# A change to a kernel

A Trainium2 kernel in Tile for eight cores. Each change is traced through the code before it is run; then its result is given, and at the end why.

## The inputs

From the reference program:

~~~python
kernel_name = 'mk_adaln_d1_jaxref_r4_1bcd97'
~~~

The reference program's inputs, by name, type and shape, before any split over the cores:

~~~text
L0_attn_x: bfloat16 [4, 1024, 256]
L0_attn_Wq_w: bfloat16 [256, 256]
L0_attn_Wq_b: bfloat16 [256]
L0_attn_Wk_w: bfloat16 [256, 256]
L0_attn_Wk_b: bfloat16 [256]
L0_attn_Wv_w: bfloat16 [256, 256]
L0_attn_Wv_b: bfloat16 [256]
L0_attn_Wo_w: bfloat16 [256, 256]
L0_attn_Wo_b: bfloat16 [256]
L0_ffn_cond: bfloat16 [4, 1024, 128]
L0_ffn_mask: bfloat16 [4, 1024]
L0_ffn_W_shared: bfloat16 [256, 256]
L0_ffn_W_expert: bfloat16 [256, 256]
L0_ffn_W_gate: bfloat16 [256, 7]
L0_ffn_bias: bfloat16 [256]
L0_c: bfloat16 [4, 256]
L0_wmod: bfloat16 [256, 1536]
~~~

## The kernel

This version passes the check below.

~~~python
from concourse import bass, mybir
from contextlib import ExitStack
BF = mybir.dt.bfloat16
F32 = mybir.dt.float32
U32 = mybir.dt.uint32
ALU = mybir.AluOpType
ACT = mybir.ActivationFunctionType
AX = mybir.AxisListType
ET = mybir.EngineType
def input_shard_spec():
    return {
        "L0_attn_x": (("core_a", "core_b"), None, None),
        "L0_c": (("core_a", "core_b"), None),
    }
def kernel(tc, ins, outs):
    nc = tc.nc
    x = ins["L0_attn_x"]
    out = outs[0]
    D, T, NT, H, S = 256, 1024, 4, 16, 16
    mm = nc.tensor.matmul
    hp = nc.gpsimd.partition_id() % 2
    h = nc.sync.partition_id() % 2
    with ExitStack() as ctx:
        cst = ctx.enter_context(tc.sbuf_pool(name="cst", bufs=1))
        wk = ctx.enter_context(tc.sbuf_pool(name="wk", bufs=2))
        pP = ctx.enter_context(tc.sbuf_pool(name="pP", bufs=6))
        xs = cst.tile([128, 8, D], BF, name="xs")
        rows = cst.tile([10, 128], BF, name="rows")
        w_nat = {n: cst.tile([128, 2, D], BF, name="n" + n) for n in ("q", "k", "v", "o", "s", "e")}
        wmod = cst.tile([128, 2, 6 * D], BF, name="wmod")
        xo = cst.tile([128, NT, D], BF, name="xo")
        W = {"q": ins["L0_attn_Wq_w"], "k": ins["L0_attn_Wk_w"], "v": ins["L0_attn_Wv_w"],
             "o": ins["L0_attn_Wo_w"], "s": ins["L0_ffn_W_shared"], "e": ins["L0_ffn_W_expert"]}
        xv = x[:].rearrange("o (j p) d -> p (o j) d", p=128)
        wmv = ins["L0_wmod"][:].rearrange("(c p) e -> p c e", p=128)
        bias_src = [ins["L0_c"][:].rearrange("o (r f) -> (o r) f", r=2)] + [
            ins[n][:].rearrange("(r f) -> r f", r=2)
            for n in ("L0_attn_Wq_b", "L0_attn_Wv_b", "L0_attn_Wo_b", "L0_ffn_bias")]
        CC, BQ, BV, BO, FB = 0, 2, 4, 6, 8
        def ldw(eng, n):
            eng.dma_start(out=w_nat[n][:], in_=W[n][:].rearrange("(c p) d -> p c d", p=128))
        def ldr(eng, k):
            eng.dma_start(out=rows[2 * k:2 * k + 2, :], in_=bias_src[k])
        nc.sync.dma_start(out=xs[:, 0:2, :], in_=xv[:, 0:2, :])
        ldr(nc.scalar, 0)
        nc.sync.dma_start(out=xs[:, 2:4, :], in_=xv[:, 2:4, :])
        nc.scalar.dma_start(out=wmod[:, :, 0:512], in_=wmv[:, :, 0:512])
        ldw(nc.sync, "q")
        ldw(nc.sync, "k")
        ldr(nc.sync, 1)
        ldw(nc.sync, "v")
        nc.sync.dma_start(out=xs[:, 4:8, :], in_=xv[:, 4:8, :])
        for k in range(2, 5):
            ldr(nc.sync, k)
        nc.sync.dma_start(out=wmod[:, :, 512:1536], in_=wmv[:, :, 512:1536])
        ldw(nc.sync, "o")
        ldw(nc.sync, "s")
        ldw(nc.sync, "e")
        xov = x[:].rearrange("o (t p h) d -> p (o t) h d", p=128, h=2)
        nc.sync.dma_start(out=xo[:].rearrange("p t (h d) -> p t h d", h=1), in_=xov[:, :, bass.ds(h, 1), :])
        zero = cst.tile([128, 512], BF, name="zero")
        nc.vector.memset(zero[:].bitcast(U32), 0)
        ident = cst.tile([128, 128], BF, name="ident")
        nc.vector.memset(ident[:], 0.0)
        eoe = cst.tile([128, 3, 64], BF, name="eoe")
        nc.vector.memset(eoe[:], 0.0)
        hm8 = cst.tile([128, 8], BF, name="hm8")
        nc.vector.memset(hm8[:], 1.0)
        mhalf = cst.tile([128, 2], F32, name="mhalf")
        nc.vector.memset(mhalf[:], -0.5)
        sd = cst.tile([128, 1], F32, name="sd")
        epsc = cst.tile([128, 1], F32, name="epsc")
        nc.vector.memset(epsc[:], 1e-5)
        mfull = cst.tile([128, 65], BF, name="mfull")
        nc.vector.memset(mfull[:], 1.0)
        vaug = [cst.tile([128, 2, H, S + 1], BF, name=f"vaug{t}") for t in range(NT)]
        for t in range(NT):
            nc.vector.memset(vaug[t][:, :, :, S:S + 1], 1.0)
        ones = cst.tile([128, 128], BF, name="ones")
        nc.vector.memset(ones[:], 1.0)
        nc.gpsimd.affine_select(out=ident[:], in_=ident[:], compare_op=ALU.not_equal, fill=1.0, base=0,
                                pattern=[[-1, 128]], channel_multiplier=1)
        nc.gpsimd.affine_select(out=eoe[:, 0:2, :], in_=eoe[:, 0:2, :], compare_op=ALU.not_equal, fill=1.0,
                                base=0, pattern=[[-1, 2], [-2, 64]], channel_multiplier=1)
        nc.gpsimd.affine_select(out=hm8[:], in_=hm8[:], compare_op=ALU.is_ge, fill=0.0, base=0,
                                pattern=[[-16, 8]], channel_multiplier=1)
        nc.gpsimd.affine_select(out=hm8[:], in_=hm8[:], compare_op=ALU.is_ge, fill=0.0, base=15,
                                pattern=[[16, 8]], channel_multiplier=-1)
        swap = cst.tile([128, 128], BF, name="swap")
        pL = [cst.tile([128, H, 128], BF, name=f"pL{t}") for t in range(NT)]
        for t in range(2):
            nc.vector.memset(pL[t][:].bitcast(U32)[:, :, 32:64], 0)
        perm = cst.tile([128, 128], BF, name="perm")
        mask = cst.tile([128, 64], BF, name="mask")
        hm = cst.tile([128, 8, 128], BF, name="hm")
        hT = [[cst.tile([128, 256], BF, name=f"hT{t}{k}") for k in range(2)] for t in range(NT)]
        kT = [cst.tile([128, 2, 256], BF, name=f"kT{t}") for t in range(NT)]
        qP = [[cst.tile([128, 8, 128], BF, name=f"qP{t}{e}") for e in range(2)] for t in range(NT)]
        wT = {n: cst.tile([128, 2, D], BF, name="t" + n) for n in ("q", "k", "v", "o", "f", "f0")}
        modA = cst.tile([128, 4], F32, name="modA")
        mod = cst.tile([128, 8], F32, name="mod")
        SA, CA, GA, SB, CB, GB = 0, 2, 0, 2, 4, 6
        flat = "p a b -> p (a b)"
        def bn(src, st, mv, i):
            nc.vector.bn_stats(out=st[:, i, :], in_=src)
            nc.vector.bn_aggr(out=mv[:, i, :], in_=st[:, i, :])
        def rstd(mv, n):
            ve = wk.tile([128, 2], F32, name="ve")
            nc.gpsimd.tensor_scalar(out=ve[:, 0:n], in0=mv[:, 0:n, 1], scalar1=1e-5, scalar2=0.0, op0=ALU.add, op1=ALU.add)
            rs = wk.tile([128, 2], F32, name="rs")
            nc.gpsimd.tensor_tensor(out=rs[:, 0:n], in0=ve[:, 0:n], in1=mhalf[:, 0:n], op=ALU.pow)
            return rs
        xh = [None] * NT
        lnst = [(cst.tile([128, 2, 6], F32, name=f"st{t}"), cst.tile([128, 2, 2], F32, name=f"mv{t}")) for t in range(NT)]
        def norm_bn(t, i):
            bn(xs[:, 2 * t + 1 - i, :], lnst[t][0], lnst[t][1], i)
        def norm_rs(t):
            xh[t] = rstd(lnst[t][1], 2)
        def norm_bns(t, i):
            nc.vector.bn_stats(out=lnst[t][0][:, i, :], in_=xs[:, 2 * t + 1 - i, :])
        def norm_fin(t):
            st, mv = lnst[t]
            for i in range(2):
                nc.vector.bn_aggr(out=mv[:, i, :], in_=st[:, i, :])
            norm_rs(t)
        def norm_stats(t):
            st, mv = lnst[t]
            for i in range(2):
                nc.vector.bn_stats(out=st[:, i, :], in_=xs[:, 2 * t + 1 - i, :])
            for i in range(2):
                nc.vector.bn_aggr(out=mv[:, i, :], in_=st[:, i, :])
            norm_rs(t)
        def normalize(t):
            mv, rs = lnst[t][1], xh[t]
            xh[t] = cst.tile([128, 2, D], BF, name=f"xh{t}")
            for i in range(2):
                nc.vector.tensor_scalar(out=xh[t][:, i, :], in0=xs[:, 2 * t + 1 - i, :], scalar1=mv[:, i, 0:1],
                                        scalar2=rs[:, i:i + 1], op0=ALU.subtract, op1=ALU.mult)
        def wtrans(p, src):
            for dc in range(2):
                for ec in range(2):
                    mm(p[:, dc * 256 + ec * 128: dc * 256 + ec * 128 + 128],
                       lhsT=src[:, ec, dc * 128:(dc + 1) * 128], rhs=ident[:], start=True, stop=True)
        def tposeT(t, ps):
            for kc in range(2):
                for i in range(2):
                    mm(ps[kc][:, i * 128: i * 128 + 128], lhsT=xh[t][:, i, kc * 128:(kc + 1) * 128], rhs=perm[:],
                       start=True, stop=True)
        def proj_k(t, p):
            for et in range(2):
                for kc in range(2):
                    mm(p[:, et * 256:(et + 1) * 256], lhsT=wT["k"][:, kc, et * 128:(et + 1) * 128],
                       rhs=hT[t][kc][:], start=(kc == 0), stop=(kc == 1))
        def proj_q(t, p):
            for et in range(2):
                for kc in range(2):
                    mm(p[:, et * 128:(et + 1) * 128], lhsT=wT["q"][:, kc, et * 128:(et + 1) * 128],
                       rhs=hT[t][kc][:].rearrange("p (j n) -> p j n", n=128)[:, :, 0:64], start=(kc == 0), stop=(kc == 1))
        def proj_v(t, p):
            for i in range(2):
                for kc in range(2):
                    mm(p[:, i * 256:(i + 1) * 256], lhsT=hT[t][kc][:, i * 128:(i + 1) * 128],
                       rhs=wT["v"][:, kc, :], start=(kc == 0), stop=(kc == 1))
        def evac_h(t, ps, kc, act=False):
            dst, src = hT[t][kc][:], ps[kc][:, 0:256]
            if act:
                nc.scalar.activation(dst, src, ACT.Identity, scale=modA[:, CA + kc:CA + kc + 1],
                                     bias=modA[:, SA + kc:SA + kc + 1])
            else:
                nc.vector.tensor_scalar(out=dst, in0=src, scalar1=modA[:, CA + kc:CA + kc + 1],
                                        scalar2=modA[:, SA + kc:SA + kc + 1], op0=ALU.mult, op1=ALU.add)
        def evac_k(t, p, act=False):
            (nc.scalar.copy if act else nc.vector.tensor_copy)(kT[t][:].rearrange(flat), p[:])
        def evac_v(t, p, act=False):
            (nc.scalar.copy if act else nc.vector.tensor_copy)(
                vaug[t][:, :, :, 0:S], p[:].rearrange("p (j h s) -> p j h s", j=2, h=H))
        qb = [cst.tile([128, 2, 128], BF, name=f"qb{t}") for t in range(NT)]
        def evac_q(t, p):
            nc.vector.tensor_tensor(out=qb[t][:], in0=p[:, 0:256].rearrange("p (e n) -> p e n", e=2),
                                    in1=cols[:, BQ:BQ + 2].unsqueeze(2).broadcast_to([128, 2, 128]), op=ALU.add)
        def expand(t, et):
            nc.vector.tensor_tensor(out=qP[t][et][:], in0=qb[t][:, et, :].unsqueeze(1).broadcast_to([128, 8, 128]),
                                    in1=hm[:], op=ALU.mult)
        def expand_pool(t, et):
            for hd in range(8):
                nc.gpsimd.tensor_scalar(out=qP[t][et][:, hd, :], in0=qb[t][:, et, :], scalar1=hmf[:, hd:hd + 1],
                                        scalar2=0.0, op0=ALU.mult, op1=ALU.add)
        banks = []
        for t in range(NT):
            full = [(t, "F", c, g) for c in range(2 * t) for g in range(4)]
            n = 8 if t == NT - 1 else len(full)
            banks += full[:n] + [(t, "E", 2 * t + 1, g) for g in range(4)] + [(t, "L", 2 * t, g) for g in range(2)] + full[n:]
        units, i = [], 0
        while i < len(banks):
            n = min((2, 2, 1)[len(units) % 3], len(banks) - i)
            units.append(banks[i:i + n])
            i += n
        NU = len(units)
        first_of, last_of = {}, {}
        for b in banks:
            first_of.setdefault(b[0], b)
            last_of[b[0]] = b
        def bank_et(b):
            return b[3] if b[1] == "L" else b[3] // 2
        def qk(u, st):
            for n, (t, kind, c, g) in enumerate(u):
                kc = slice((c % 2) * 128, (c % 2) * 128 + 128)
                if kind == "L":
                    et, rhs = g, qP[t][g][:, :, 0:64]
                else:
                    et, rhs = g // 2, qP[t][g // 2][:, 4 * (g % 2):4 * (g % 2) + 4, :]
                mm(st[:, n, :], lhsT=kT[c // 2][:, et, kc], rhs=rhs, start=True, stop=True)
        def runs(u):
            r, n = [], 0
            while n < len(u):
                m = n + 1
                while m < len(u) and (u[m][1] == "L") == (u[n][1] == "L"):
                    m += 1
                r.append((n, m))
                n = m
            return r
        def expo(u, st, pt):
            for n, m in runs(u):
                t, kind, c, g = u[n]
                if kind == "L":
                    nc.scalar.activation(pL[t][:, 8 * g:8 * g + 8 * (m - n), 0:64],
                                         st[:, n:m, :].rearrange("p n (h c) -> p (n h) c", c=64), ACT.Exp, scale=1.0 / 16.0)
                else:
                    nc.scalar.activation(pt[:, 4 * n:4 * m, :].rearrange(flat), st[:, n:m, :].rearrange(flat), ACT.Exp,
                                         scale=1.0 / 16.0)
        def masks(u, pt, eng):
            for n, (t, kind, c, g) in enumerate(u):
                if kind == "E" and (n == 0 or u[n - 1][1] != "E"):
                    m = 2 if len(u) > n + 1 and u[n + 1][1] == "E" else 1
                    v, k = pt[:, 4 * n:4 * n + 4 * m, 64:128], 4 * m
                elif kind == "L" and (n == 0 or u[n - 1][1] != "L"):
                    m = 2 if len(u) > n + 1 and u[n + 1][1] == "L" else 1
                    v, k = pL[t][:, 8 * g:8 * g + 8 * m, 0:64], 8 * m
                else:
                    continue
                eng.tensor_tensor(out=v, in0=v, in1=mask[:].unsqueeze(1).broadcast_to([128, k, 64]), op=ALU.mult)
        def pvb(b, n, pt):
            t, kind, c, g = b
            heads = range(8 * g, 8 * g + 8) if kind == "L" else range(4 * g, 4 * g + 4)
            for a, hd in enumerate(heads):
                lw = pL[t][:, hd, :] if kind == "L" else pt[:, 4 * n + a, :]
                mm(obank[:, hd * 17:(hd + 1) * 17], lhsT=lw, rhs=vaug[c // 2][:, c % 2, hd, :],
                   start=(b == first_of[t] and a == 0), stop=(b == last_of[t] and hd == heads[-1]), skip_group_check=True)
        rowR = cst.tile([128, 2, D], BF, name="rowR")
        rowF = cst.tile([128, 2, D], F32, name="rowF")
        fin = [cst.tile([128, D], BF, name=f"fin{t}") for t in range(NT)]
        every = [cst.tile([128, 8, D], BF, name=f"every{t}") for t in range(NT)]
        def modulate_mm(p, lo, hi):
            for m in range(lo, hi):
                for kc in range(2):
                    mm(p[:, m - lo:m - lo + 1], lhsT=wmod[:, kc, m * 128:(m + 1) * 128], rhs=sil[:, kc:kc + 1],
                       start=(kc == 0), stop=(kc == 1))
        def modulate(p, dst, lo, hi):
            modulate_mm(p, lo, hi)
            nc.vector.tensor_scalar(out=dst[:], in0=p[:, 0:hi - lo], scalar1=0.5, scalar2=None, op0=ALU.mult)
        wog = cst.tile([128, 2, D], BF, name="wog")
        wfg = cst.tile([128, 2, D], BF, name="wfg")
        wse = cst.tile([128, 2, D], F32, name="wse")
        bb = cst.tile([128, 4], F32, name="bb")
        rep = cst.tile([128, 4, 128], BF, name="rep")
        dg = cst.tile([128, 4, 128], BF, name="dg")
        tl = {}
        per_t = lambda n, shape, dt: [cst.tile(shape, dt, name=f"{n}{t}") for t in range(NT)]
        ri_all = cst.tile([128, NT, H], F32, name="ri_all")
        ri = [ri_all[:, t, :] for t in range(NT)]
        SAFE = 1e25
        okc = cst.tile([128, NT, H], F32, name="okc")
        oks = cst.tile([128, 2], BF, name="oks")
        okall = cst.tile([128, 8, 2], BF, name="okall")
        flag = cst.tile([1, 2], U32, name="flag")
        fsum = cst.tile([1, 2], F32, name="fsum")
        on = per_t("on", [128, D], BF)
        oT = per_t("oT", [128, 2, 128], BF)
        st2 = per_t("lst", [128, 6], F32)
        mv2 = per_t("lmv", [128, 2], F32)
        ve2 = per_t("lve", [128, 1], F32)
        rs2 = per_t("lrs", [128, 1], F32)
        h2 = per_t("h2", [128, D], BF)
        hT2 = per_t("hTT", [128, 2, 128], BF)
        xb = per_t("xb", [128, D], F32)
        x1 = per_t("x1", [128, D], F32)
        x1b = per_t("x1b", [128, D], F32)
        sgn = cst.tile([128, 2, 2], F32, name="sgn")
        def transpose2(p, src, idm):
            for c in range(2):
                mm(p[:, c * 128:(c + 1) * 128], lhsT=src[:, c * 128:(c + 1) * 128], rhs=idm[:], start=True, stop=True)
        def proj(p, act, w):
            for c in range(2):
                mm(p[:, 0:256], lhsT=act[:, c, :], rhs=w[:, c, :], start=(c == 0), stop=(c == 1))
        def wo(t, p):
            x = p[:, 0:256]
            mm(x, lhsT=ident[:], rhs=xo[:, t, :], start=True, stop=False, skip_group_check=True)
            mm(x, lhsT=ones[:], rhs=rowR[:, 0, :], start=False, stop=False, skip_group_check=True)
            for c in range(2):
                mm(x, lhsT=oT[t][:, c, :], rhs=wT["o"][:, c, :], start=False, stop=(c == 1), skip_group_check=True)
        def ffn(t, p):
            x = p[:, 0:256]
            mm(x, lhsT=ones[:], rhs=rowR[:, 1, :], start=False, stop=False, skip_group_check=True)
            for c in range(2):
                mm(x, lhsT=hT2[t][:, c, :], rhs=wT["f"][:, c, :], start=False, stop=(c == 1), skip_group_check=True)
        def rowsum(p):
            for k, w in ((0, "o"), (1, "f0")):
                o = p[:, k * 256:(k + 1) * 256]
                mm(o, lhsT=ones[:], rhs=dg[:, 2 * k:2 * k + 2, :].rearrange(flat), start=True, stop=False)
                for kc in range(2):
                    mm(o, lhsT=rep[:, 2 * k + kc, :], rhs=wT[w][:, kc, :], start=False, stop=(kc == 1))
        def send(t):
            cc.remote_dma_broadcast_einops(every[t][:], fin[t][:], remote_sem=cc.sems[t], repeat="R p f -> S p R f")
            cc.wait_inc(cc.sems[t], 16, acquire=[every[t][:]])
            store(t, every[t])
        nmask = cst.tile([128, 2, 128], BF, name="nmask")
        mx = cst.tile([128, 2], F32, name="mx")
        pS = cst.tile([128, T], BF, name="pS")
        pST = cst.tile([128, 8, 128], BF, name="pST")
        every2 = cst.tile([128, 8, D], BF, name="again")
        def store(t, src):
            nc.sync.dma_start(out=out[:].rearrange("b (t p h) e -> t p b (h e)", p=128, h=2)[t],
                              in_=src[:].rearrange("p (b h) e -> p b (h e)", h=2))
        def row_sums_ok():
            nc.vector.tensor_scalar(out=okc[:], in0=ri_all[:], scalar1=1.0 / SAFE, scalar2=SAFE, op0=ALU.max, op1=ALU.min)
            nc.vector.tensor_tensor(out=okc[:], in0=okc[:], in1=ri_all[:], op=ALU.is_equal)
            nc.vector.tensor_reduce(out=oks[:], in_=okc[:].rearrange("p t h -> p (t h)").unsqueeze(1).broadcast_to([128, 2, NT * H]),
                                    axis=AX.X, op=ALU.min)
            cc.remote_dma_broadcast_einops(okall[:], oks[:], remote_sem=cc.sems[NT], repeat="R p f -> S p R f")
            cc.wait_inc(cc.sems[NT], 16, acquire=[okall[:]])
        def read_flag(p):
            mm(p[0:1, 0:16], lhsT=ones[:, 0:1], rhs=okall[:].rearrange(flat), start=True, stop=True)
            nc.vector.tensor_reduce(out=fsum[:, 0:1], in_=p[0:1, 0:16], axis=AX.X, op=ALU.add)
            nc.vector.tensor_scalar(out=flag[:, 0:1], in0=fsum[:, 0:1], scalar1=2047.5, scalar2=None, op0=ALU.is_lt)
            return nc.values_load(flag[0:1, 0:1], min_val=0, max_val=1)
        def tail_plain(t, m0, m1):
            ov = obank[:, 0:272].rearrange("p (h s) -> p h s", s=17)
            nc.vector.reciprocal(ri[t], ov[:, :, 16])
            nc.vector.tensor_tensor(out=on[t][:].rearrange("p (h s) -> p h s", s=16), in0=ov[:, :, 0:16],
                                    in1=ri[t].unsqueeze(2).broadcast_to([128, H, 16]), op=ALU.mult)
            transpose2(m0, on[t], swap)
            nc.vector.tensor_copy(oT[t][:].rearrange(flat), m0[:, 0:256])
            wo(t, m1)
            bn(m1[:, 0:256], st2[t][:].unsqueeze(1), mv2[t][:].unsqueeze(1), 0)
            nc.scalar.activation(sd[:], mv2[t][:, 1:2], ACT.Sqrt, bias=epsc[:])
            nc.vector.reciprocal(rs2[t][:], sd[:])
            nc.vector.tensor_scalar(out=h2[t][:], in0=m1[:, 0:256], scalar1=mv2[t][:, 0:1], scalar2=rs2[t][:],
                                    op0=ALU.subtract, op1=ALU.mult)
            transpose2(m0, h2[t], ident)
            nc.vector.tensor_copy(hT2[t][:].rearrange(flat), m0[:, 0:256])
            ffn(t, m1)
            nc.vector.tensor_copy(fin[t][:], m1[:, 0:256])
        def redo():
            m0, m1 = mbank
            v = nc.vector
            BIG = 1e38
            v.memset(nmask[:], 0.0)
            v.memset(nmask[:, 0, 64:128], -BIG)
            for j in range(2):
                v.tensor_scalar(out=nmask[:, j, 64 * j:64 * j + 64], in0=mask[:], scalar1=-1.0, scalar2=BIG, op0=ALU.add, op1=ALU.mult)
            sc = sbuf[0][:].rearrange("p a b -> p (a b)")
            tr = sbuf[1][:].rearrange("p a b -> p (a b)")
            for t in range(NT):
                n = 256 * (t + 1)
                for hd in range(H):
                    et = hd // 8
                    for c in range(t + 1):
                        mm(sc[:, c * 256:(c + 1) * 256], lhsT=qP[t][et][:, hd % 8, :], rhs=kT[c][:, et, :], start=True, stop=(c < t),
                           skip_group_check=True)
                    for j in range(2):
                        mm(sc[:, n - 256 + j * 128:n - 128 + j * 128], lhsT=nmask[:, j, :], rhs=ident[:], start=False, stop=True,
                           skip_group_check=True)
                    v.tensor_reduce(out=mx[:, 0:1], in_=sc[:, 0:n], axis=AX.X, op=ALU.max)
                    v.tensor_scalar(out=mx[:, 1:2], in0=mx[:, 0:1], scalar1=-1.0 / 16.0, scalar2=None, op0=ALU.mult)
                    nc.scalar.activation(pS[:, 0:n], sc[:, 0:n], ACT.Exp, bias=mx[:, 1:2], scale=1.0 / 16.0)
                    for j in range(2 * (t + 1)):
                        mm(tr[:, j * 128:(j + 1) * 128], lhsT=pS[:, j * 128:(j + 1) * 128], rhs=ident[:], start=True, stop=True)
                    v.tensor_copy(pST[:].rearrange(flat)[:, 0:n], tr[:, 0:n])
                    for j in range(2 * (t + 1)):
                        mm(obank[:, hd * 17:(hd + 1) * 17], lhsT=pST[:, j, :], rhs=vaug[j // 2][:, j % 2, hd, :],
                           start=(hd == 0 and j == 0), stop=(hd == H - 1 and j == 2 * t + 1), skip_group_check=True)
                tail_plain(t, m0, m1)
                cc.remote_dma_broadcast_einops(every2[:], fin[t][:], remote_sem=cc.sems[NT + 1 + t], repeat="R p f -> S p R f")
                cc.wait_inc(cc.sems[NT + 1 + t], 16, acquire=[every2[:]])
                store(t, every2)
        with tc.collective(replica_groups=[list(range(8))], shared_outs=[e[:] for e in every] + [okall[:], every2[:]], sems=2 * NT + 1) as cc, \
                tc.manual_schedule(engines={ET.PE, ET.Activation, ET.DVE, ET.Pool}):
            nc.gpsimd.tensor_copy(eoe[:, 2, :], eoe[:, 0, :])
            nc.gpsimd.tensor_copy(perm[:], eoe[:].rearrange("p a b -> p (a b)")[:, bass.ds(hp * 64, 128)])
            psA = tc.psum_pool(name="psA", bufs=1)
            with psA as pool0:
                A = [pool0.tile([128, 512], F32, name=f"A{k}") for k in range(8)]
                def warm(n, w=512):
                    for _ in range(n):
                        mm(A[7][:, 0:w], lhsT=zero[:, 0:128], rhs=zero[:, 0:w], start=True, stop=True)
                warm(5)
                cols = cst.tile([128, 4], F32, name="cols")
                cols2 = cst.tile([128, 6], F32, name="cols2")
                hmf = cst.tile([128, 8], F32, name="hmf")
                th = cst.tile([128, 2], F32, name="th")
                sil = cst.tile([128, 2], BF, name="sil")
                pc = A[6]
                mm(pc[:, 0:2], lhsT=rows[0:2, :], rhs=ident[0:2, 0:2], start=True, stop=True)
                nc.scalar.activation(th[:], pc[:, 0:2], ACT.Tanh, scale=0.5)
                nc.scalar.copy(hm[:], hm8[:].unsqueeze(2).broadcast_to([128, 8, 128]))
                norm_stats(0)
                norm_bn(1, 0)
                nc.vector.scalar_tensor_tensor(out=sil[:], in0=th[:], scalar=1.0, in1=pc[:, 0:2], op0=ALU.add, op1=ALU.mult)
                warm(3)
                normalize(0)
                modulate(A[5], modA, 0, 4)
                nc.vector.tensor_scalar_add(modA[:, CA:CA + 2], modA[:, CA:CA + 2], 1.0)
                norm_bn(1, 1)
                wtrans(A[0], w_nat["q"])
                nc.scalar.copy(wT["q"][:].rearrange(flat), A[0][:])
                tposeT(0, A[2:4])
                wtrans(A[1], w_nat["k"])
                warm(1)
                evac_h(0, A[2:4], 0, act=True)
                evac_h(0, A[2:4], 1)
                norm_rs(1)
                nc.scalar.copy(wT["k"][:].rearrange(flat), A[1][:])
                mm(pc[:, 0:4], lhsT=rows[0:4, :], rhs=ident[0:4, 0:4], start=True, stop=True)
                nc.vector.tensor_copy(cols[:], pc[:, 0:4])
                proj_q(0, A[4])
                evac_q(0, A[4])
                expand(0, 0)
                proj_k(0, A[5])
                evac_k(0, A[5], act=True)
                wtrans(A[6], w_nat["v"])
                nc.scalar.copy(wT["v"][:].rearrange(flat), A[6][:])
                nc.gpsimd.tensor_copy(hmf[:], hm8[:])
                nc.gpsimd.affine_select(out=mfull[0:64, 0:64], in_=mfull[0:64, 0:64], compare_op=ALU.is_ge, fill=0.0,
                                        base=0, pattern=[[1, 64]], channel_multiplier=-1)
                nc.gpsimd.affine_select(out=mfull[64:128, :], in_=mfull[64:128, :], compare_op=ALU.is_ge, fill=0.0,
                                        base=-1, pattern=[[1, 65]], channel_multiplier=-1)
                nc.gpsimd.tensor_copy(mask[0:64, :], mfull[0:64, 0:64])
                nc.gpsimd.tensor_copy(mask[64:128, :], mfull[64:128, bass.ds(hp, 64)])
                nc.gpsimd.tensor_copy(swap[:, 0:64], ident[:, 64:128])
                nc.gpsimd.tensor_copy(swap[:, 64:128], ident[:, 0:64])
                for t in range(2, 4):
                    nc.gpsimd.memset(pL[t][:].bitcast(U32)[:, :, 32:64], 0)
            psX = ctx.enter_context(tc.psum_pool(name="psX", bufs=1, reuse_waits="tile"))
            sbuf = [psX.tile([128, n, 512], F32, name=f"s{k}") for k, n in enumerate((2, 2, 1))]
            obank = psX.tile([128, 512], F32, name="obank")
            mbank = [psX.tile([128, 512], F32, name=f"m{k}") for k in range(2)]
            NP = 8
            pbuf = [cst.tile([128, 8, 128], BF, name=f"p{k}") for k in range(NP)]
            ops, order = {}, []
            P, A_, V, G = "PE", "ACT", "DVE", "POOL"
            LAT = {P: 205, A_: 175, V: 150, G: 110}
            def op(name, eng, dur, deps, fn, alloc=None, free=None, due=None):
                ops[name] = dict(eng=eng, dur=dur, deps=list(deps), fn=fn, alloc=alloc, free=free, due=due)
                order.append(name)
            mslot = {}
            M = lambda key: mbank[mslot[key]]
            Mh = lambda key: [mbank[mslot[key]][:, 0:256], mbank[mslot[key]][:, 256:512]]
            def stage_ops(t):
                if t > 1:
                    for i in range(2):
                        op(f"bn{i}{t}", V, 335, [], lambda i=i: nc.vector.bn_stats(
                            out=lnst[t][0][:, i, :], in_=xs[:, 2 * t + 1 - i, :]))
                    def ag():
                        for i in range(2):
                            nc.vector.bn_aggr(out=lnst[t][1][:, i, :], in_=lnst[t][0][:, i, :])
                    op(f"ag{t}", V, 155, [f"bn0{t}", f"bn1{t}"], ag)
                    op(f"rs{t}", G, 950, [f"ag{t}"], lambda: norm_rs(t))
                op(f"xh{t}", V, 512, [f"rs{t}"] if t > 1 else [], lambda: normalize(t))
                op(f"T{t}", P, 264, [f"xh{t}"], lambda: tposeT(t, Mh(f"T{t}")), alloc=f"T{t}")
                for kc in range(2):
                    op(f"hT{kc}{t}", V, 452, [f"T{t}"], lambda kc=kc: evac_h(t, Mh(f"T{t}"), kc), free=f"T{t}" if kc else None)
                hts = [f"hT0{t}", f"hT1{t}"]
                op(f"Q{t}", P, 264, hts, lambda: proj_q(t, M(f"Q{t}")), alloc=f"Q{t}")
                op(f"qb{t}", V, 335, [f"Q{t}"], lambda: evac_q(t, M(f"Q{t}")), free=f"Q{t}")
                for et in range(2):
                    if t == 3:
                        op(f"qP{t}{et}", G, 2720, [f"qb{t}"], lambda et=et: expand_pool(t, et))
                    else:
                        op(f"qP{t}{et}", V, 602, [f"qb{t}"], lambda et=et: expand(t, et))
                op(f"K{t}", P, 525, hts, lambda: proj_k(t, M(f"K{t}")), alloc=f"K{t}")
                op(f"kT{t}", V, 598, [f"K{t}"], lambda: evac_k(t, M(f"K{t}")), free=f"K{t}")
                op(f"V{t}", P, 525, hts, lambda: proj_v(t, M(f"V{t}")), alloc=f"V{t}")
                op(f"vt{t}", V, 598, [f"V{t}"], lambda: evac_v(t, M(f"V{t}")), free=f"V{t}")
            op("qP01", V, 602, [], lambda: expand(0, 1))
            op("V0", P, 525, [], lambda: proj_v(0, M("V0")), alloc="V0")
            op("vt0", A_, 478, ["V0"], lambda: evac_v(0, M("V0"), act=True), free="V0")
            for t in range(1, NT):
                stage_ops(t)
            prev_pv = None
            for k, u in enumerate(units):
                deps = [f"exp{k - 3}"] if k >= 3 else []
                for b in u:
                    t, c = b[0], b[2]
                    if t > 0:
                        deps.append(f"qP{t}{bank_et(b)}")
                    elif bank_et(b):
                        deps.append("qP01")
                    if c // 2 > 0:
                        deps.append(f"kT{c // 2}")
                op(f"qk{k}", P, 263 * len(u), deps, lambda k=k: qk(units[k], sbuf[k % 3]))
                deps = [f"qk{k}"] + ([f"exp{k - 1}"] if k else [])
                if k >= NP:
                    deps += [f"pv{k - NP}_{n}" for n in range(len(units[k - NP]))]
                op(f"exp{k}", A_, sum(427 * (m - n) + 52 for n, m in runs(u)), deps,
                   lambda k=k: expo(units[k], sbuf[k % 3], pbuf[k % NP]))
                ms = [b for b in u if b[1] != "F"]
                if ms:
                    pool = ms[0][0] == 0 or (ms[0][0] == 1 and ms[0][1] == "E")
                    n_el = sum(256 if b[1] == "E" else 512 for b in ms)
                    op(f"mk{k}", G if pool else V, n_el * 2.08 + 60 if pool else n_el * 0.53 + 70, [f"exp{k}"],
                       lambda k=k, e=(nc.gpsimd if pool else nc.vector): masks(units[k], pbuf[k % NP], e))
                for n, b in enumerate(u):
                    t = b[0]
                    deps = [f"mk{k}" if ms else f"exp{k}", f"vt{b[2] // 2}"] + ([prev_pv] if prev_pv else [])
                    if b == first_of[t] and t > 0:
                        deps.append(f"on{t - 1}")
                    op(f"pv{k}_{n}", P, (16 if b[1] == "L" else 4) * (27 if b[1] != "L" else 13.5), deps,
                       lambda k=k, n=n, b=b: pvb(b, n, pbuf[k % NP]))
                    prev_pv = f"pv{k}_{n}"
                    if b == last_of[t] and t < NT - 1:
                        lastpv = prev_pv
                        ov = obank[:, 0:272].rearrange("p (h s) -> p h s", s=17)
                        op(f"ri{t}", V, 165, [lastpv], lambda t=t: nc.vector.reciprocal(ri[t], ov[:, :, 16]))
                        op(f"on{t}", V, 335, [f"ri{t}"], lambda t=t: nc.vector.tensor_tensor(
                            out=on[t][:].rearrange("p (h s) -> p h s", s=16), in0=ov[:, :, 0:16],
                            in1=ri[t].unsqueeze(2).broadcast_to([128, H, 16]), op=ALU.mult))
            op("rc", P, 60, [], lambda: mm(M("rc")[:, 0:10], lhsT=rows[:], rhs=ident[0:10, 0:10], start=True, stop=True), alloc="rc")
            op("cols2", V, 75, ["rc"], lambda: nc.vector.tensor_copy(cols2[:], M("rc")[:, 4:10]), free="rc")
            op("wse", G, 1105, [], lambda: nc.gpsimd.tensor_tensor(out=wse[:], in0=w_nat["s"][:], in1=w_nat["e"][:], op=ALU.add))
            op("md", P, 440, [], lambda: modulate_mm(M("md"), 4, 12), alloc="md")
            op("mod", V, 75, ["md"], lambda: nc.vector.tensor_scalar(out=mod[:], in0=M("md")[:, 0:8], scalar1=0.5, scalar2=None,
                                                                  op0=ALU.mult), free="md")
            def gates():
                gv = mod[:].rearrange("p (a b) -> p a b", b=2)[:, 0::3, :]
                e = nc.gpsimd
                e.tensor_scalar(out=sgn[:], in0=gv, scalar1=0.0, scalar2=2.0, op0=ALU.is_ge, op1=ALU.mult)
                e.tensor_scalar(out=sgn[:], in0=sgn[:], scalar1=-1.0, scalar2=0.0, op0=ALU.add, op1=ALU.add)
                e.tensor_tensor(out=gv, in0=gv, in1=sgn[:], op=ALU.mult)
                e.tensor_scalar(out=gv, in0=gv, scalar1=0.25, scalar2=0.0, op0=ALU.max, op1=ALU.add)
                e.tensor_tensor(out=gv, in0=gv, in1=sgn[:], op=ALU.mult)
                e.tensor_scalar(out=mod[:, CB:CB + 2], in0=mod[:, CB:CB + 2], scalar1=1.0, scalar2=0.0, op0=ALU.add, op1=ALU.add)
                e.tensor_tensor(out=bb[:, 0:2], in0=mod[:, GA:GA + 2], in1=cols2[:, 2:4], op=ALU.mult)
                e.tensor_tensor(out=bb[:, 2:4], in0=mod[:, GB:GB + 2], in1=cols2[:, 4:6], op=ALU.mult)
            op("gates", G, 1850, ["mod", "cols2"], gates)
            def scaled(dst, src, g):
                for ec in range(2):
                    nc.vector.tensor_scalar(out=dst[:, ec, :], in0=src[:, ec, :], scalar1=mod[:, g + ec:g + ec + 1],
                                            scalar2=None, op0=ALU.mult)
            op("wog", V, 400, ["gates"], lambda: scaled(wog, w_nat["o"], GA))
            op("wfg", V, 500, ["gates", "wse"], lambda: scaled(wfg, wse, GB))
            def diag():
                for k in range(4):
                    nc.vector.tensor_scalar(out=dg[:, k, :], in0=ident[:], scalar1=bb[:, k:k + 1], scalar2=None, op0=ALU.mult)
            def repl():
                for k in range(4):
                    src = cols2[:, k:k + 1] if k < 2 else mod[:, SB + k - 2:SB + k - 1]
                    nc.vector.tensor_scalar(out=rep[:, k, :], in0=ones[:], scalar1=src, scalar2=None, op0=ALU.mult)
            op("dg", V, 680, ["gates"], diag)
            op("rep", V, 680, ["mod", "cols2"], repl)
            op("tWo", P, 264, ["wog"], lambda: wtrans(M("tWo"), wog), alloc="tWo")
            op("wTo", V, 598, ["tWo"], lambda: nc.vector.tensor_copy(wT["o"][:].rearrange(flat), M("tWo")[:]), free="tWo")
            op("tWf", P, 264, ["wfg"], lambda: wtrans(M("tWf"), wfg), alloc="tWf")
            op("wTf0", V, 598, ["tWf"], lambda: nc.vector.tensor_copy(wT["f0"][:].rearrange(flat), M("tWf")[:]), free="tWf")
            def wtf():
                for kc in range(2):
                    nc.gpsimd.tensor_scalar(out=wT["f"][:, kc, :], in0=wT["f0"][:, kc, :], scalar1=mod[:, CB + kc:CB + kc + 1],
                                            scalar2=0.0, op0=ALU.mult, op1=ALU.add)
            op("wTf", G, 890, ["wTf0"], wtf)
            op("rsum", P, 790, ["wTo", "wTf0", "dg", "rep"], lambda: rowsum(M("rsum")), alloc="rsum")
            op("rowF", V, 598, ["rsum"], lambda: nc.vector.tensor_copy(rowF[:].rearrange(flat), M("rsum")[:]), free="rsum")
            op("rowR", G, 900, ["rowF"], lambda: nc.gpsimd.tensor_scalar(
                out=rowR[:].rearrange(flat), in0=rowF[:].rearrange(flat), scalar1=1.0 / 128.0, scalar2=0.0, op0=ALU.mult,
                op1=ALU.add))
            for t in range(NT - 1):
                op(f"xb{t}", G, 623, ["rowF"], lambda t=t: nc.gpsimd.tensor_tensor(out=xb[t][:], in0=xo[:, t, :], in1=rowF[:, 0, :],
                                                                                op=ALU.add))
            for t in range(NT - 1):
                def tops(t):
                    op(f"t1{t}", P, 131, [f"on{t}"], lambda: transpose2(M(f"t1{t}"), on[t], swap), alloc=f"t1{t}")
                    op(f"oT{t}", V, 331, [f"t1{t}"], lambda: nc.vector.tensor_copy(oT[t][:].rearrange(flat), M(f"t1{t}")[:, 0:256]),
                       free=f"t1{t}")
                    op(f"x{t}", P, 262, [f"oT{t}", "wTo"], lambda: proj(M(f"x{t}"), oT[t], wT["o"]), alloc=f"x{t}")
                    op(f"x1{t}", V, 335, [f"x{t}", f"xb{t}"], lambda: nc.vector.tensor_tensor(
                        out=x1[t][:], in0=M(f"x{t}")[:, 0:256], in1=xb[t][:], op=ALU.add), free=f"x{t}")
                    op(f"x1b{t}", G, 680, [f"x1{t}"], lambda: nc.gpsimd.tensor_tensor(out=x1b[t][:], in0=x1[t][:], in1=rowF[:, 1, :],
                                                                                   op=ALU.add))
                    op(f"lb{t}", V, 335, [f"x1{t}"], lambda: nc.vector.bn_stats(out=st2[t][:], in_=x1[t][:]))
                    op(f"la{t}", V, 75, [f"lb{t}"], lambda: nc.vector.bn_aggr(out=mv2[t][:], in_=st2[t][:]))
                    def rstd2():
                        nc.gpsimd.tensor_scalar(out=ve2[t][:], in0=mv2[t][:, 1:2], scalar1=1e-5, scalar2=0.0, op0=ALU.add, op1=ALU.add)
                        nc.gpsimd.tensor_tensor(out=rs2[t][:], in0=ve2[t][:], in1=mhalf[:, 0:1], op=ALU.pow)
                    op(f"lr{t}", G, 780, [f"la{t}"], rstd2)
                    op(f"h2{t}", V, 323, [f"lr{t}"], lambda: nc.vector.tensor_scalar(
                        out=h2[t][:], in0=x1[t][:], scalar1=mv2[t][:, 0:1], scalar2=rs2[t][:], op0=ALU.subtract, op1=ALU.mult))
                    op(f"t2{t}", P, 131, [f"h2{t}"], lambda: transpose2(M(f"t2{t}"), h2[t], ident), alloc=f"t2{t}")
                    op(f"hTT{t}", V, 331, [f"t2{t}"], lambda: nc.vector.tensor_copy(hT2[t][:].rearrange(flat), M(f"t2{t}")[:, 0:256]),
                       free=f"t2{t}")
                    op(f"f{t}", P, 262, [f"hTT{t}", "wTf"], lambda: proj(M(f"f{t}"), hT2[t], wT["f"]), alloc=f"f{t}")
                    op(f"fin{t}", V, 335, [f"f{t}", f"x1b{t}"], lambda: nc.vector.tensor_tensor(
                        out=fin[t][:], in0=M(f"f{t}")[:, 0:256], in1=x1b[t][:], op=ALU.add), free=f"f{t}",
                       due=(40000, 44000, 49000)[t])
                    op(f"send{t}", G, 60, [f"fin{t}"], lambda: send(t))
                tops(t)
            now0 = {P: 16600, A_: 16950, V: 16500, G: 17800}
            tk = 17300.0
            for k in range(NU):
                tk += ops[f"exp{k}"]["dur"] + 15
                ops[f"exp{k}"]["due"] = tk
            for k in range(NU):
                for n in range(len(units[k])):
                    ops[f"pv{k}_{n}"]["due"] = ops[f"exp{min(k + 5, NU - 1)}"]["due"]
            succ = {n: [] for n in ops}
            for n, o in ops.items():
                for d in o["deps"]:
                    succ[d].append(n)
            late = {}
            def latest(n):
                if n not in late:
                    o = ops[n]
                    e = o["due"] if o["due"] is not None else 60000.0
                    for m in succ[n]:
                        e = min(e, latest(m) - (LAT[o["eng"]] if ops[m]["eng"] != o["eng"] else 0))
                    late[n] = e - o["dur"]
                return late[n]
            import sys
            sys.setrecursionlimit(10000)
            for n in ops:
                latest(n)
            free_at = dict(now0)
            mfree = [17200.0, 17000.0]
            done, pend, plan = {}, list(order), []
            def ready(n):
                o, r = ops[n], 0.0
                for d in o["deps"]:
                    if d not in done:
                        return None
                    same = ops[d]["eng"] == o["eng"]
                    r = max(r, done[d] + (LAT[ops[d]["eng"]] if not same else (130 if o["eng"] in (V, G) else 0)))
                if o["alloc"]:
                    r = max(r, min(mfree))
                return r
            clock = min(free_at.values())
            while pend:
                best = None
                for e in (P, A_, V, G):
                    cand = []
                    for n in pend:
                        if ops[n]["eng"] == e:
                            r = ready(n)
                            if r is not None:
                                cand.append((max(r, free_at[e]), late[n], n))
                    if not cand:
                        continue
                    s0 = min(c[0] for c in cand)
                    pick = min((c for c in cand if c[0] <= s0 + 30), key=lambda c: c[1])
                    for c in cand:
                        if c[1] < pick[1] and c[0] < pick[0] + ops[pick[2]]["dur"] and c[1] < pick[0] + ops[pick[2]]["dur"]:
                            if c[0] - pick[0] < 400:
                                pick = c
                    if best is None or pick[0] < best[0]:
                        best = (pick[0], e, pick[2])
                st_, e, n = best
                o = ops[n]
                pend.remove(n)
                end = st_ + o["dur"]
                if o["alloc"]:
                    i = min((k for k in range(2) if mfree[k] <= st_), key=lambda k: -mfree[k])
                    mslot[o["alloc"]] = i
                    mfree[i] = 1e9
                if o["free"]:
                    mfree[mslot[o["free"]]] = end + LAT[o["eng"]]
                done[n] = end
                free_at[e] = end
                plan.append((st_, n))
            plan.sort(key=lambda z: z[0])
            for _, n in plan:
                ops[n]["fn"]()
            t = NT - 1
            ov = obank[:, 0:272].rearrange("p (h s) -> p h s", s=17)
            m0, m1 = mbank
            nc.vector.reciprocal(ri[t], ov[:, :, 16])
            nc.vector.tensor_tensor(out=on[t][:].rearrange("p (h s) -> p h s", s=16), in0=ov[:, :, 0:16],
                                    in1=ri[t].unsqueeze(2).broadcast_to([128, H, 16]), op=ALU.mult)
            row_sums_ok()
            transpose2(m0, on[t], swap)
            nc.scalar.copy(oT[t][:].rearrange(flat), m0[:, 0:256])
            wo(t, m1)
            nc.vector.bn_stats(out=st2[t][:], in_=m1[:, 0:256])
            nc.vector.bn_aggr(out=mv2[t][:], in_=st2[t][:])
            nc.scalar.activation(sd[:], mv2[t][:, 1:2], ACT.Sqrt, bias=epsc[:])
            nc.vector.reciprocal(rs2[t][:], sd[:])
            nc.vector.tensor_scalar(out=h2[t][:], in0=m1[:, 0:256], scalar1=mv2[t][:, 0:1], scalar2=rs2[t][:],
                                    op0=ALU.subtract, op1=ALU.mult)
            transpose2(m0, h2[t], ident)
            nc.scalar.copy(hT2[t][:].rearrange(flat), m0[:, 0:256])
            ffn(t, m1)
            nc.scalar.copy(fin[t][:], m1[:, 0:256])
            unsafe = read_flag(m0)
            send(t)
            with tc.If(unsafe != 0, preferred_fallthrough_block=False):
                redo()
~~~

## The check

Each version is built for the chip and then run in the instruction-level simulator with its race detector on. The run must end, and the outputs must be finite and agree with the reference within bounds. A version can fail by a data race, a semaphore race, a deadlock, NaN or inf, wrong values, a read of memory that it has not written, or a refusal by the build. The simulator fills memory that was never written with NaN and refuses most reads of bytes that still belong to an earlier tile. Tile gives a tile its slot at its first write; tiles of one tag take their slots in the order in which the code first writes them, while other ready work may be reordered; a deadlock over slots is found when the kernel is built.

## Change 1, to the kernel above

~~~diff
--- before.py
+++ after.py
@@ -322,7 +322,7 @@
             nc.sync.dma_start(out=out[:].rearrange("b (t p h) e -> t p b (h e)", p=128, h=2)[t],
                               in_=src[:].rearrange("p (b h) e -> p b (h e)", h=2))
         def row_sums_ok():
-            nc.vector.tensor_scalar(out=okc[:], in0=ri_all[:], scalar1=1.0 / SAFE, scalar2=SAFE, op0=ALU.max, op1=ALU.min)
+            nc.vector.tensor_scalar(out=okc[:], in0=ri_all[:], scalar1=1.0 / SAFE, scalar2=1.0 / SAFE, op0=ALU.max, op1=ALU.min)
             nc.vector.tensor_tensor(out=okc[:], in0=okc[:], in1=ri_all[:], op=ALU.is_equal)
             nc.vector.tensor_reduce(out=oks[:], in_=okc[:].rearrange("p t h -> p (t h)").unsqueeze(1).broadcast_to([128, 2, NT * H]),
                                     axis=AX.X, op=ALU.min)
~~~

### Trace

1. The diff has one hunk, in `row_sums_ok`. The `tensor_scalar` that writes `okc` from `ri_all` keeps `op0=ALU.max` with `1.0 / SAFE`, and its `op1=ALU.min` scalar goes from `SAFE` (1e25) to `1.0 / SAFE` (1e-25). The buffers touched are `okc` [128, 4, 16] F32 and `ri_all` of the same shape. No bank, semaphore, tag or shape changes.

2. Values of `okc`. For a reciprocal r, the old line gave min(max(r, 1e-25), 1e25), which is r for any r in range. The new line gives min(max(r, 1e-25), 1e-25). Since max(r, 1e-25) >= 1e-25, the result is 1e-25 for every finite r. The next line, `in1=ri_all[:], op=ALU.is_equal`, therefore yields 1 only where r equals fp32(1e-25) exactly. With ordinary inputs, the row sum is a sum of exp(score/16) over at least one unmasked key, so r lies near 1e-3 to 1. Every entry of `okc` becomes 0.

3. Flag. `tensor_reduce` with min writes 0 into `oks` [128, 2]; the broadcast fills `okall` [128, 8, 2] with zeros from all eight cores. `read_flag` multiplies by `ones[:, 0:1]`, giving sixteen zeros in `p[0:1, 0:16]`; their sum is 0. In the passing version the sum is 16 * 128 = 2048, and 2048 < 2047.5 is false. Now 0 < 2047.5 is true, `flag` is 1, and `unsafe != 0` holds on all cores alike. `redo()` runs where it previously did not.

4. Does running `redo` break a collective count? All eight cores see the same `okall`, so all eight enter. Semaphores `cc.sems[NT + 1 + t]` for t = 0..3 are 5..8, and `sems=2 * NT + 1` is 9, so indices 0..8 exist. Each is used once and waited for 16. No core is left behind.

5. Is `every2` reused safely? For t = 0 the broadcast writes `every2`, the wait acquires it, and `store(0, every2)` reads it by DMA from SP. For t = 1 another core's broadcast writes this core's `every2`. Could a fast core write before a slow core's store has read it? The sender's own store completion says nothing about the receiver's. Between the two sends each core recomputes sixteen heads, but every core's send at t = 1 follows its wait at t = 0, and that wait shows only that the data has arrived, not that the peer's store has finished. Whether the collective object adds a readiness handshake is decided in its builder: a Tile page says a collective has ready signals for which its peers wait. Such a ready signal per broadcast, tied to the local readers of `every2`, would order this. The helper's body is not printed, but `shared_outs` lists `every2[:]` and the original design relies on this path.

6. Does `redo` compute correctly? `sc` is `sbuf[0]` flattened to 1024 columns, two banks; `tr` is `sbuf[1]` likewise. For t = 3, n = 1024, chunk c covers columns c*256 to c*256+255, two per bank. Each QK matmul has `start=True`; the second in a bank clears bits for the bank but not data, and its own columns set again. The masks then go to the last chunk, columns n-256 to n-1, which was the last written with its bits set, so they accumulate. At t = 0, chunk 0 is the last and the same holds.

7. Mask content. For j = 0, `nmask[:, 0, 64:128]` is -BIG and columns 0..63 hold (mask-1)*BIG, either 0 or -1e38 in bf16. As `lhsT=nmask[:, j, :]` with identity, output is nmask.T: query row, key column. That matches L banks keeping queries 0:64 and E banks masking 64:128. The row maximum is finite, exp of about -1e38/16 gives 0, and every query keeps a key.

8. PV. `pST` holds keys by query; `start` only at hd = 0, j = 0 clears `obank`, and later heads find clear bits and overwrite, then accumulate. `tail_plain` reads `ri[t]`, `on`, `wo`, `ffn` with `xo`, `rowR` and both weights ready. At `ffn` the first matmul lands on bits set by `wo` in `m1`, and `transpose2` writes only `m0`. The output for t is the same formula as the main path's last tile.

9. `qP[t][et]` and `kT`, `vaug` are constants of `cst` and all written earlier, including `qP33` forms by Pool. `pL` and `pbuf` are not needed. `store` overwrites `out` after the first store; both are on SP through Tile's tracking.

10. Weighing: the flag is certainly 1, so `redo` certainly runs, and its arithmetic holds on the printed lines. The riskiest access is the repeated remote write into `every2`, whose closing line is `shared_outs=[...every2[:]]` with its wait. The forecast is a pass, slower, with a data race the main alternative.

Verdict before the run: it passes the check (chance of passing: 69 in 100).

### Result

The version failed with a data race.

~~~text
concourse.bass_interp.WorkerRaceCondition: Worker process crashed during simulation: 1 (exit code 1), 3 (exit code 1), 4 (exit code 1), 5 (exit code 1), 6 (exit code 1), 7 (exit code 1), 8 (exit code 1)
Worker 1 raised bass_rust.RaceCondition: Multi-core race on again_288: prior op issued by core 1, current op issued by core 1 (detected on core 0)
WRITE(again_288) without proper synchronization with prior op WRITE(again_288) that updates collective_5_88 to 6, but this WRITE only waited on collective_5_88 >= 0.
Prior Instruction I-1364 :  PL RemoteDMABroadcastHostgenTriggerAnt out=[dt.bfloat16@again_288_set:[[2048, 128], [1, 2048]]] in=[dt.bfloat16@fin0_219_set:[[256, 128], [1, 256]]] contiguous_bytes=512 remote_sem=106 remote_sem_name=collective_5_88 local_sem_update=SyncUpdate(sync_type='semaphore', id=124, ant_name='DMAHOSTGEN2_88', update_mode='sem-add-imm', update_value=16, update_reg=None) src_stride_d=0 src_stride_i=262144 src_stride_j=0 dst_stride_s=512 dst_stride_i=262144 dst_stride_j=0 dim_i=128 dim_j=1 dst_shared=False cce=0 cce_dtype=0 replica_group_size=8 port_peer_only=False  layer=time [cut]
Current Instruction I-1644 :  PL RemoteDMABroadcastHostgenTriggerAnt wait:S[DVE_88]>=247 out=[dt.bfloat16@again_288_set:[[2048, 128], [1, 2048]]] in=[dt.bfloat16@fin1_220_set:[[256, 128], [1, 256]]] contiguous_bytes=512 remote_sem=107 remote_sem_name=collective_6_88 local_sem_update=SyncUpdate(sync_type='semaphore', id=125, ant_name='DMAHOSTGEN3_88', update_mode='sem-add-imm', update_value=16, update_reg=None) src_stride_d=0 src_stride_i=262144 src_stride_j=0 dst_stride_s=512 dst_stride_i=262144 dst_stride_j=0 dim_i=128 dim_j=1 dst_shared=False cce=0 cce_dtype=0 replica_group_size=8 port_peer_ [cut]
Prior Instruction Traceback:
File "kernel.py", line 701, in kernel
redo()
File "kernel.py", line 383, in redo
cc.remote_dma_broadcast_einops(every2[:], fin[t][:], remote_sem=cc.sems[NT + 1 + t], repeat="R p f -> S p R f")
~~~

## Trying a fix

The message, cut in its current instruction, names two pushes by core 1, detected on core 0. `I-1364` sends `fin0` into `again_288` and raises `collective_5_88`, which is `cc.sems[NT + 1 + t]` at t = 0; `I-1644` sends `fin1` into the same `every2` with `collective_6_88`, having waited on `DVE_88` but not on core 0's `collective_5_88`. Step 5's order fails: core 1's `cc.wait_inc` covers only the arrivals on core 1 itself, so nothing shows that core 0 received or stored the first round. The hunk's second `1.0 / SAFE` makes the flag 1 and exposes the dormant reuse. A repair must end it for all four rounds. One destination per `t`, as `every` has, protects both the landing and the store without a handshake; waiting only for arrival would leave peers' stores open.

~~~diff
--- before.py
+++ after.py
@@ -318,5 +318,5 @@
         pS = cst.tile([128, T], BF, name="pS")
         pST = cst.tile([128, 8, 128], BF, name="pST")
-        every2 = cst.tile([128, 8, D], BF, name="again")
+        every2 = [cst.tile([128, 8, D], BF, name=f"again{t}") for t in range(NT)]
         def store(t, src):
             nc.sync.dma_start(out=out[:].rearrange("b (t p h) e -> t p b (h e)", p=128, h=2)[t],
@@ -381,8 +381,8 @@
                            start=(hd == 0 and j == 0), stop=(hd == H - 1 and j == 2 * t + 1), skip_group_check=True)
                 tail_plain(t, m0, m1)
-                cc.remote_dma_broadcast_einops(every2[:], fin[t][:], remote_sem=cc.sems[NT + 1 + t], repeat="R p f -> S p R f")
-                cc.wait_inc(cc.sems[NT + 1 + t], 16, acquire=[every2[:]])
-                store(t, every2)
-        with tc.collective(replica_groups=[list(range(8))], shared_outs=[e[:] for e in every] + [okall[:], every2[:]], sems=2 * NT + 1) as cc, \
+                cc.remote_dma_broadcast_einops(every2[t][:], fin[t][:], remote_sem=cc.sems[NT + 1 + t], repeat="R p f -> S p R f")
+                cc.wait_inc(cc.sems[NT + 1 + t], 16, acquire=[every2[t][:]])
+                store(t, every2[t])
+        with tc.collective(replica_groups=[list(range(8))], shared_outs=[e[:] for e in every] + [okall[:]] + [e[:] for e in every2], sems=2 * NT + 1) as cc, \
                 tc.manual_schedule(engines={ET.PE, ET.Activation, ET.DVE, ET.Pool}):
             nc.gpsimd.tensor_copy(eoe[:, 2, :], eoe[:, 0, :])
~~~

Each redo round now writes a destination that no other round writes or stores, and its own semaphore still gains 16. The three extra tiles add 12 KiB per partition to roughly 152 KiB of printed tiles, below about 208 KiB usable. The forced `redo` stays. The remaining risk is a fault in its later rounds or numerics that the early race hid, or a limit on shared outputs; the recounted mask and accumulation arithmetic make a pass likely. Chance of passing: 84 in 100.

The patched version passed the check.

The run confirms that one destination per `t` in `redo()` clears the race, and that the 12 KiB added per partition and the longer `shared_outs` list build; the patched version was not run on a chip. It cures the reuse for arrivals and stores alike and adds no order. The forced `redo()` stays, and only SBUF space is given up. No other printed destination is pushed into twice.

## Why change 1 failed

The deciding rule comes from the tools' source: a default `cc.wait_inc` executes nothing and delays this core's later accesses to the acquired buffer until the arrivals on this core; it does not show that a peer has received or stored the round whose arrivals it waits for. The passing kernel has the same `redo()` lines; there `tc.If(unsafe != 0` was not taken, and that alone protected them. Sixteen heads of recomputation likely keep two pushes apart (not run). Neither the printed code nor the message shows damage on a chip, but nothing rules it out: a push could overwrite `every2` on a core that lags and has not yet stored the round before.

The trace in hindsight. Step 5 reached the right buffer, but asked only whether the peer's store had read it; the conflict reported is with the same sender's earlier push. It said "every core's send at t = 1 follows its wait at t = 0". That holds for each core's own arrivals, but it shows nothing of core 0's landing or store. It then supposed a ready signal per broadcast, which the message does not bear out for this push, and took `shared_outs` as evidence, though a listing there gives no order between these two pushes. Its remark that the original design relies on this path proves nothing either, since the passing run never enters `redo()`. The code showed a single `every2` rewritten four times, with nothing between one send and the next to show that a peer had received or stored the round before, while `every` had one tile per `t`, the form that the patched version copies.

Step 10 repeats the error by naming `shared_outs=[...every2[:]]` as the closing line. Step 9 names `qP33`, but only `qP30` and `qP31` exist for t = 3. Step 2's range for r, 1e-3 to 1, is unsupported, though the flag needs only that one entry differs from 1e-25. Steps 3 and 4 hold: 2048 against 0, and indices 5 to 8 of 9 semaphores.

To carry over. When a change makes a dormant arm run, check every buffer that peers push into more than once: a default `cc.wait_inc` orders only the local core's accesses, so a second push needs an order that comes from the receiver, or its own buffer.
